# A change to a kernel

A Trainium2 kernel in raw Bass. Each change is traced through the code before it is run; then its result is given, and at the end why.

## The inputs

From the reference program:

~~~python
kernel_name = 'mk_decoder_postln_d1_seqx_r8_54f964'
~~~

The reference program's inputs, by name, type and shape:

~~~text
x: float32 [8, 128, 512]
ctx_4096: float32 [8, 128, 512]
L0_attn_w_qkv: float32 [512, 6144]
L0_attn_w_o: float32 [4096, 512]
L0_xattn_Wq: float32 [512, 4096]
L0_xattn_Wk: float32 [512, 1024]
L0_xattn_Wv: float32 [512, 1024]
L0_xattn_Wo: float32 [4096, 512]
L0_xattn_q_norm_w: float32 [128]
L0_xattn_k_norm_w: float32 [128]
L0_ffn_w1q: float32 [1376, 128]
L0_ffn_a1: float32 [2, 512]
L0_ffn_b1: float32 [1376, 2]
L0_ffn_w3q: float32 [1376, 128]
L0_ffn_a3: float32 [2, 512]
L0_ffn_b3: float32 [1376, 2]
L0_ffn_w2q: float32 [512, 344]
L0_ffn_a2: float32 [2, 1376]
L0_ffn_b2: float32 [512, 2]
~~~

## The kernel

This version passes the check below. Parts that the changes do not touch are left out, as marked.

~~~python
from contextlib import ExitStack
import numpy as np
import concourse.bass as bass
from concourse import mybir
F32 = mybir.dt.float32
F32R = mybir.dt.float32r
ACT = mybir.ActivationFunctionType
ALU = mybir.AluOpType
AX = mybir.AxisListType
P = 128
B = 8
S = 128
D = 512
NC = D // P
HD = 128
G = 8
HPG = 4
STEPS = G * B
TOK = B * S
HALF = TOK // 2
SCALE = float(HD) ** -0.5
RMS_EPS = 1e-6
LN_EPS = 1e-5
FF = 1376
QF = FF // 4
# ... lines 26 to 31 stand in the diff
def need(eng, sem, count):
    if isinstance(count, int) and count <= 0:
        return
    eng.wait_ge(sem, count)
def live(g, b, shift):
    return not isinstance(g, int) or 0 <= B * g + b + shift < STEPS
def build(nc, t):
    with ExitStack() as top:
        def alloc(scope, name, shape, dt=F32):
            return scope.enter_context(nc.sbuf_tensor(name, shape, dt))
        def sem(name):
            return top.enter_context(nc.semaphore(name))
        acc = alloc(top, "acc", [P, B, D])
        ident = alloc(top, "ident", [P, P])
# ... lines 46 to 55 left out
        ps = top.enter_context(nc.psum_tensor("ps", [P, 8, 512], F32))
        attn = ExitStack()
        xH = alloc(attn, "xH", [P, NC, TOK], F32R)
        xL = alloc(attn, "xL", [P, NC, TOK], F32R)
        cH = alloc(attn, "cH", [P, NC, TOK], F32R)
        cL = alloc(attn, "cL", [P, NC, TOK], F32R)
        QH = alloc(attn, "QH", [P, 2, HPG, HALF], F32R)
        QL = alloc(attn, "QL", [P, 2, HPG, HALF], F32R)
        KHL = alloc(attn, "KHL", [P, 2, 2, 2 * S], F32R)
        VH = alloc(attn, "VH", [P, 4, 2, HD], F32R)
        VL = alloc(attn, "VL", [P, 4, 2, HD], F32R)
        wqH = alloc(attn, "wqH", [P, HPG, NC, HD], F32R)
        wqL = alloc(attn, "wqL", [P, HPG, NC, HD], F32R)
        wkH = alloc(attn, "wkH", [P, NC, 2 * HD], F32R)
        wkL = alloc(attn, "wkL", [P, NC, 2 * HD], F32R)
        woH = alloc(attn, "woH", [P, HPG, D], F32R)
        woL = alloc(attn, "woL", [P, HPG, D], F32R)
        rawq = alloc(attn, "rawq", [P, 2, NC, HD])
        rawko = alloc(attn, "rawko", [P, HPG * D])
        pr = alloc(attn, "pr", [P, HPG, 2 * S])
        PH = alloc(attn, "PH", [P, 2, HPG * S], F32R)
        PL = alloc(attn, "PL", [P, 2, HPG * S], F32R)
        OH = alloc(attn, "OH", [P, 2, HPG * S], F32R)
# ... lines 79 to 92 left out
        sq = alloc(only2, "sq", [P, HALF])
        junk = alloc(only2, "junk", [P, 2, HD])
        kss = alloc(only2, "kss", [P, 2, 2])
        kms = alloc(only2, "kms", [P, 2])
        krs = alloc(only2, "krs", [P, 2])
        qms = alloc(only2, "qms", [P, HPG])
# ... lines 99 to 124 stand in the diff
        def pair(name):
            return [sem(f"{name}{a}") for a in range(2)]
        q_done, kv_done, kt_done, sc_done = pair("q_done"), pair("kv_done"), pair("kt_done"), pair("sc_done")
        pt_done, pv_done, o_done = pair("pt_done"), pair("pv_done"), pair("o_done")
        sq_done = sem("sq_done")
        act_kv, act_k, act_p, act_exp, act_q, act_o = (pair(n) for n in (
            "act_kv", "act_k", "act_p", "act_exp", "act_q", "act_o"))
        dve_v, dve_k, dve_max, dve_p, dve_rs, dve_q, dve_o, dve_y = (pair(n) for n in (
            "dve_v", "dve_k", "dve_max", "dve_p", "dve_rs", "dve_q", "dve_o", "dve_y"))
        dve_bias, dve_add, dve_nm, dve_qms = sem("dve_bias"), sem("dve_add"), sem("dve_nm"), sem("dve_qms")
        pool_p = pair("pool_p")
        pool_kms, pool_krs, pool_k, pool_q = sem("pool_kms"), sem("pool_krs"), sem("pool_k"), sem("pool_q")
        in_q = [sem(f"in_q{i}") for i in range(2)]
        in_kv, in_o, in_bias = sem("in_kv"), sem("in_o"), sem("in_bias")
        in_x = [sem(f"in_x{i}") for i in range(2 * NC)]
        in_acc, in_w = sem("in_acc"), sem("in_w")
        in_c = [sem(f"in_c{i}") for i in range(2)]
        act_wq, act_wkv, act_wo = sem("act_wq"), sem("act_wkv"), sem("act_wo")
        pool_wq, pool_wo, dve_wkv, dve_wo = sem("pool_wq"), sem("pool_wo"), sem("dve_wkv"), sem("dve_wo")
        act_x, dve_x, act_c, pool_c = sem("act_x"), sem("dve_x"), sem("act_c"), sem("pool_c")
        z_id, id_ok, half_ok, ones_ok, qkw_ok = sem("z_id"), sem("id_ok"), sem("half_ok"), sem("ones_ok"), sem("qkw_ok")
# ... lines 146 to 154 stand in the diff
        lora2_done, ff_tt2H, ff_tt2L = sem("lora2_done"), sem("ff_tt2H"), sem("ff_tt2L")
        ff_hsH, ff_hsL, down_done, ff_y = sem("ff_hsH"), sem("ff_hsL"), sem("down_done"), sem("ff_y")
        l3_bn, l3_mv, l3_ve, l3_rs, l3_ok, out_ok = (sem(n) for n in ("l3_bn", "l3_mv", "l3_ve", "l3_rs", "l3_ok", "out_ok"))
        def steps(eng, a, step, last):
            for s in range(-4, B):
                step(a, s // B, s % B)
            with eng.Fori(1, G - 1) as g:
                for b in range(B):
# ... lines 163 to 168 stand in the diff
        @block.sync
        def _(sp):
            def load_q(w, m, first=False):
                if not first:
                    need(sp, pool_wq, HPG * w + m - 1)
                sp.dma_start(rawq[:, m % 2], t["wq"][w, m]).then_inc(in_q[m % 2], 16)
# ... lines 175 to 185 left out
            for i in range(2 * NC):
                n, c = i // NC, i % NC
                cols = slice(n * HALF, (n + 1) * HALF)
# ... lines 189 to 212 left out
            def load_context(j):
                need(sp, pool_c, j - 1)
                sp.dma_start(rawc[:, j % 2], t["cT"][j // 2][:, (j % 2) * HALF:(j % 2 + 1) * HALF]).then_inc(in_c[j % 2], 16)
            load_context(0)
            load_context(1)
            group(0, G - 1, G - 1, True)
            for j in range(2, 2 * NC):
                load_context(j)
# ... lines 221 to 239 stand in the diff
            sp.wait_ge(out_ok, 16 * B)
        @block.tensor
        def _(pe):
            def parts(lH, lL, rH, rL):
                return ((lH, rH), (lH, rL), (lL, rH))
            def project_q(a, g, b):
                gq, half, m = q_block(g, b)
                n = B * g + b + 4
                s = B * g + b
# ... lines 249 to 256 stand in the diff
                    need(pe, dve_lnt, B)
# ... lines 258 to 264 stand in the diff
                need(pe, dve_qms, n)
                for i in range(HPG):
                    mm = pe.matmul(ps[:, B_T, i:i + 1], sq[:, i * S:(i + 1) * S], ones[:, :], start=i == 0,
                                   stop=i == HPG - 1, skip_group_check=True)
                mm.then_inc(sq_done, 1)
            def project_kv(a, g, b):
                s2 = B * g + b + 2
                bb_ = (b + 2) % B
                if bb_ == 0:
                    need(pe, dve_wkv, g + (b + 2) // B + G * a + 1)
                need(pe, dve_v[a], s2)
                if a == 0 and isinstance(g, int) and s2 == 0:
                    pe.wait_ge(dve_x, NC)
                if a == 1 and isinstance(g, int) and s2 == 0:
                    need(pe, pool_c, 2 * NC)
                    need(pe, dve_lnt, B)
                tiles = ((xH, xL),) if a == 0 else ((cH, cL), (xH, xL))
                for j, (sH, sL) in enumerate(tiles):
                    for c in range(NC):
                        tok = slice(bb_ * S, (bb_ + 1) * S)
                        for i, (l, r) in enumerate(parts(sH[:, c, tok], sL[:, c, tok], wkH[:, c, :], wkL[:, c, :])):
                            mm = pe.matmul(ps[:, B_P1, j * 2 * HD:(j + 1) * 2 * HD], l, r,
                                           start=c == 0 and i == 0, stop=c == NC - 1 and i == 2)
                mm.then_inc(kv_done[a], 1)
            def turn_keys(a, g, b):
                s1 = B * g + b + 1
                par = (b + 1) % 2
                if a == 0:
# ... lines 293 to 299 stand in the diff
                mm.then_inc(kt_done[a], 1)
            def scores(a, g, b):
                s = B * g + b
                half, tok = b // 4, slice((b % 4) * S, (b % 4 + 1) * S)
# ... lines 304 to 308 left out
                for h in range(HPG):
                    out = ps[:, B_S + h // 2, h % 2 * 256:h % 2 * 256 + 256]
                    if a == 0:
                        pe.matmul(out, QH[:, half, h, tok], KHL[:, b % 2, :, 0:n], start=True, stop=False,
                                  skip_group_check=True)
                        mm = pe.matmul(out[:, 0:n], QL[:, half, h, tok], KHL[:, b % 2, 0, 0:n], start=False, stop=True,
                                       skip_group_check=True)
# ... lines 316 to 329 left out
            def weigh_values(a, g, b):
# ... lines 331 to 335 left out
                for j in range(a + 1):
                    for i, (l, r) in enumerate(parts(VH[:, v, j], VL[:, v, j], PH[:, j, :], PL[:, j, :])):
                        mm = pe.matmul(ps[:, B_O, :], l, r, start=j == 0 and i == 0, stop=j == a and i == 2)
                mm.then_inc(pv_done[a], 1)
            def project_out(a, g, b):
# ... lines 341 to 344 left out
                for h in range(HPG):
# ... lines 346 to 348 left out
                    for i, (l, r) in enumerate(parts(OH[:, par, tok], OL[:, par, tok], woH[:, h], woL[:, h])):
                        mm = pe.matmul(ps[:, B_Y, :], l, r, start=h == 0 and i == 0, stop=h == HPG - 1 and i == 2)
                mm.then_inc(o_done[a], 1)
            def turn_norm(b):
                need(pe, ln_ok[0], b + 1)
                need(pe, dve_k[0], min(b + STEPS - 4 + 1, STEPS))
                need(pe, dve_q[0], STEPS)
                need(pe, dve_lnt, b)
# ... lines 357 to 369 stand in the diff
                if last and live(g, b, -2):
                    project_out(a, g, b)
                if live(g, b, -1):
# ... lines 373 to 375 left out
                if a == 1 and live(g, b, 4):
                    first = isinstance(g, int) and g < 0
                    if not first:
# ... lines 379 to 389 stand in the diff
            pe.wait_ge(id_ok, 1)
# ... lines 391 to 423 stand in the diff
                    cols = slice(k * P, k * P + rows)
                    tok = slice(n * HALF, (n + 1) * HALF)
                    need(pe, ff_mid, u - 1)
                    for i in range(2):
                        out = ps[0:rows, 2 * (u % 2) + i, :]
                        for j, (l, r) in enumerate(parts(wgH[:, i, cols], wgL[:, i, cols], xsH[:, tok], xsL[:, tok])):
# ... lines 430 to 438 stand in the diff
                tok = slice(b * S, (b + 1) * S)
                if b % 4 == 0:
                    need(pe, ff_hsL, 3 * (b // 4 + 1))
                    need(pe, ff_tt2L, b // 4 + 1)
                need(pe, ff_y, b - 1)
                for k in range(3):
                    rows = KT[k]
# ... lines 446 to 450 left out
        def _(act):
            def high(out, src, scale=1.0):
                return act.activation(out, src, ACT.Copy, scale=scale)
            def split_wq(w, m):
                need(act, in_q[m % 2], 16 * (2 * w + m // 2 + 1))
                high(wqH[:, m], rawq[:, m % 2]).then_inc(act_wq, 1)
            def split_wkv(w):
                need(act, in_kv, 16 * (w + 1))
                high(wkH[:, :, :], rawko[:, 0:NC * 2 * HD].rearrange("p (c n) -> p c n", c=NC)).then_inc(act_wkv, 1)
            def split_wo(w):
# ... lines 461 to 466 stand in the diff
                if live(g, b, 1):
                    need(act, kv_done[a], s + 2)
                    kv = ps[:, B_P1, 0:(a + 1) * 2 * HD].rearrange("p (j n) -> p j n", n=2 * HD)
                    v, par = (b + 1) % 4, (b + 1) % 2
                    high(VH[:, v, 0:a + 1], kv[:, :, HD:2 * HD])
                    if a == 0:
                        act.activation(kraw[:, par, 0:1], kv[:, :, 0:HD], ACT.Copy).then_inc(act_kv[0], 1)
# ... lines 474 to 488 left out
                if live(g, b, 0):
                    need(act, dve_max[a], s + 1)
                    half = b // 4
                    for h in range(HPG):
# ... lines 493 to 495 left out
                        else:
                            x = act.activation(pr[:, h, :], ps[:, B_S + h // 2, (h % 2) * 256:(h % 2 + 1) * 256], ACT.Exp,
                                               bias=nbias[:, h:h + 1], scale=qsc[:, half, h, b % 4:b % 4 + 1],
                                               accum_out=sums[:, h:h + 1])
                    x.then_inc(act_exp[a], 1)
# ... lines 501 to 510 stand in the diff
                    need(act, lnt_done, c + 1)
                    high(xH[:, :, c * S:(c + 1) * S], ps[:, B_P0, :].rearrange("p (c n) -> p c n", c=NC)).then_inc(act_lnt, 1)
                if live(g, b, -1):
# ... lines 514 to 519 stand in the diff
                if b == 6 and refill:
                    need(act, kv_done[a], s + 2)
                    split_wkv(w + 1)
                if live(g, b, 1):
                    need(act, kt_done[a], s + 2)
                    n, par = S * (a + 1), (b + 1) % 2
                    high(KHL[:, par, 0, 0:n], ps[:, B_P0, 0:n], 1.0 if a == 0 else qkw[:, 0:1]).then_inc(act_k[a], 1)
# ... lines 527 to 530 left out
            def split_x(n):
                for c in range(NC):
                    cols = slice(n * HALF, (n + 1) * HALF)
                    act.wait_ge(in_x[n * NC + c], 16)
                    high(xH[:, c, cols], xraw[:, c, cols]).then_inc(act_x, 1)
# ... lines 536 to 538 left out
            split_x(1)
            split_wq(0, 2)
            split_wq(0, 3)
# ... lines 542 to 562 stand in the diff
                    rows = KT[k % 3]
# ... lines 564 to 581 stand in the diff
                return dve.tensor_tensor(out, src, f32(hi), ALU.subtract)
            def split_wkv(w):
                need(dve, act_wkv, w + 1)
                low(wkL[:, :, :], rawko[:, 0:NC * 2 * HD].rearrange("p (c n) -> p c n", c=NC), wkH[:, :, :]).then_inc(dve_wkv, 1)
            def norm_stats(a, b):
                dve.bn_stats(bn6[:, b, :], acc[:, b, :]).then_inc(ln_bn[a], 1)
                need(dve, ln_bn[a], b + 1)
                dve.bn_aggr(mv[:, b, :], bn6[:, b, :]).then_inc(ln_mv[a], 1)
                need(dve, ln_mv[a], b + 1)
                dve.tensor_scalar(ve[:, b:b + 1], mv[:, b, 1:2], LN_EPS, None, ALU.add).then_inc(ln_ve[a], 1)
            def norm_apply(a, b):
# ... lines 593 to 598 stand in the diff
                if live(g, b, 1):
                    need(dve, act_kv[a], s + 2)
                    kv = ps[:, B_P1, 0:(a + 1) * 2 * HD].rearrange("p (j n) -> p j n", n=2 * HD)
                    v = (b + 1) % 4
                    low(VL[:, v, 0:a + 1], kv[:, :, HD:2 * HD], VH[:, v, 0:a + 1]).then_inc(dve_v[a], 1)
                if live(g, b, 0):
# ... lines 605 to 617 left out
                    else:
# ... lines 619 to 624 left out
                        dve.tensor_tensor(nbias[:, :], nmax[:, :], qsc[:, b // 4, :, b % 4], ALU.mult).then_inc(dve_max[1], 1)
                if live(g, b, -1):
                    need(dve, act_p[a], s)
                    for j in range(a + 1):
                        x = low(PL[:, j], ps[:, B_T + j, :], PH[:, j])
# ... lines 630 to 635 stand in the diff
                        low(woL[:, h], rawko[:, h * D:(h + 1) * D], woH[:, h]).then_inc(dve_wo, 1)
                if live(g, b, 0):
                    need(dve, act_exp[a], s + 1)
                    need(dve, pool_p[a], s)
                    dve.reciprocal(rsum[:, :], sums[:, :]).then_inc(dve_rs[a], 1)
                if live(g, b, 4):
# ... lines 642 to 651 stand in the diff
                    low(xL[:, :, c * S:(c + 1) * S], ps[:, B_P0, :].rearrange("p (c n) -> p c n", c=NC),
                        xH[:, :, c * S:(c + 1) * S]).then_inc(dve_lnt, 1)
# ... lines 654 to 664 stand in the diff
                if isinstance(g, int) and s - 2 >= STEPS - B and live(g, b, -2):
                    need(dve, dve_y[a], s - 1)
                    norm_stats(a, s - 2 - (STEPS - B))
                if a == 1 and live(g, b, 4):
                    need(dve, sq_done, s + 5)
                    need(dve, pool_q, s + 4)
                    dve.tensor_scalar(qms[:, :], ps[:, B_T, 0:HPG], HD * RMS_EPS, None, ALU.add).then_inc(dve_qms, 1)
                if live(g, b, 1):
                    need(dve, act_k[a], s + 2)
                    n, par = S * (a + 1), (b + 1) % 2
                    if a == 0:
                        low(KHL[:, par, 1, 0:n], ps[:, B_P0, 0:n], KHL[:, par, 0, 0:n]).then_inc(dve_k[0], 1)
                    else:
                        dve.scalar_tensor_tensor(out=KHL[:, par, 1, 0:n], in0=ps[:, B_P0, 0:n], scalar=qkw[:, 0:1],
                                                 in1=f32(KHL[:, par, 0, 0:n]), op0=ALU.mult, op1=ALU.subtract).then_inc(dve_k[1], 1)
            def split_x(n):
                for c in range(NC):
                    cols = slice(n * HALF, (n + 1) * HALF)
                    need(dve, act_x, n * NC + c + 1)
                    low(xL[:, c, cols], xraw[:, c, cols], xH[:, c, cols]).then_inc(dve_x, 1)
# ... lines 685 to 742 stand in the diff
                    dve.tensor_tensor(acc[:, b, :], ps[:, 6 + b % 2, :], acc[:, b, :], ALU.add).then_inc(ff_y, 1)
                    need(dve, ff_y, b + 1)
                    dve.bn_stats(bn6[:, b, :], acc[:, b, :]).then_inc(l3_bn, 1)
# ... lines 746 to 748 left out
                    dve.tensor_scalar(ve[:, b:b + 1], mv[:, b, 1:2], LN_EPS, None, ALU.add).then_inc(l3_ve, 1)
# ... lines 750 to 755 left out
        def _(pool):
            def low(out, src, hi):
                return pool.tensor_tensor(out, src, f32(hi), ALU.subtract)
# ... lines 759 to 761 left out
            def step(a, g, b):
# ... lines 763 to 792 left out
                if a == 1 and live(g, b, 4):
                    _, half, m = q_block(g, b)
# ... lines 795 to 808 left out
            for m in range(HPG):
                split_wq(0, m)
# ... lines 811 to 819 stand in the diff
                    rows = KT[k % 3]
                    need(pool, ff_mid, u + 1)
                    src = mid[0:rows, u % 3]
                    out = hs[0:rows, k % 3]
                    if k < 3:
                        if n == 1:
                            need(pool, ff_hsL, k + 1)
                        pool.tensor_copy(out, src).then_inc(ff_hs, 1)
# ... lines 828 to 833 left out
def kernel(x, ctx_4096, L0_attn_w_qkv, L0_attn_w_o, L0_xattn_Wq, L0_xattn_Wk, L0_xattn_Wv, L0_xattn_Wo,
# ... lines 835 to 838 left out
    def arr(v):
        return np.asarray(v)
# ... lines 841 to 853 left out
    def hidden_tiles(w):
        out = np.zeros(w.shape[:-1] + (NT, P), w.dtype)
        for k in range(NT):
# ... lines 857 to 878 stand in the diff
    t = {n: nc.dram_tensor(f"in_{n}", v.shape, F32, kind="ExternalInput").ap() for n, v in data.items()}
    t["out"] = nc.dram_tensor("out", (B, S, D), F32, kind="ExternalOutput").ap()
# ... lines 881 to 883 left out
~~~

## The check

Each version is built for the chip and then run in the instruction-level simulator with its race detector on. The run must end, and the outputs must be finite and agree with the reference within bounds. A version can fail by a data race, a semaphore race, a deadlock, NaN or inf, wrong values, a read of memory that it has not written, or a refusal by the build. The simulator fills memory that was never written with NaN and refuses most reads of bytes that still belong to an earlier tile.

## Change 1, to the kernel above

~~~diff
--- before.py
+++ after.py
@@ -26,6 +26,10 @@
 KT = [128, 128, QF - 256]
 NT = 4 * len(KT)
 LORA = 0.5
+FF_STEPS = {STEPS: (0, 1, 2, 3), STEPS + 1: (4, 5)}
+FF_XS = {STEPS - 2: (0, 1), STEPS - 1: (2, 3), STEPS: (4, 5), STEPS + 1: (6,), STEPS + 2: (7,)}
+FF_TURN = {1: 6, 3: 7}
+FF_LORA = 6
 B_S, B_T, B_O, B_Y, B_P0, B_P1 = 0, 2, 4, 5, 6, 7
 def f32(ap):
     return ap.bitcast(F32)
@@ -99,26 +103,30 @@
         qsc = alloc(only2, "qsc", [P, 2, HPG, HPG])
         only2.close()
         attn.close()
-        x2T = alloc(top, "x2T", [P, NC, TOK])
-        xs = alloc(top, "xs", [P, B, P])
-        xsH = alloc(top, "xsH", [P, TOK], F32R)
-        xsL = alloc(top, "xsL", [P, TOK], F32R)
         wraw = alloc(top, "wraw", [P, 2, NT * P])
         wgH = alloc(top, "wgH", [P, 2, NT * P], F32R)
         wgL = alloc(top, "wgL", [P, 2, NT * P], F32R)
-        braw = alloc(top, "braw", [P, 2, NT * P])
-        bb = alloc(top, "bb", [P, 2, NT * P], F32R)
-        apad = alloc(top, "apad", [P, NC, P])
         w2raw = alloc(top, "w2raw", [P, 3, D])
         w2H = alloc(top, "w2H", [P, 3, D], F32R)
         w2L = alloc(top, "w2L", [P, 3, D], F32R)
-        a2pad = alloc(top, "a2pad", [P, NT, P])
+        apad = alloc(top, "apad", [P, NC, P])
+        xs = alloc(top, "xs", [P, B, P])
+        tt = alloc(top, "tt", [P, TOK], F32R)
+        x2T = alloc(top, "x2T", [P, NC, TOK])
+        xsH = alloc(top, "xsH", [P, TOK], F32R)
+        xsL = alloc(top, "xsL", [P, TOK], F32R)
+        tt2 = alloc(top, "tt2", [P, TOK], F32R)
         b2raw = alloc(top, "b2raw", [P, D])
         bb2 = alloc(top, "bb2", [P, D], F32R)
-        tt = alloc(top, "tt", [P, TOK], F32R)
-        tt2 = alloc(top, "tt2", [P, TOK], F32R)
+        braw = alloc(top, "braw", [P, 2, NT * P])
+        bb = alloc(top, "bb", [P, 2, NT * P], F32R)
+        a2raw = alloc(top, "a2raw", [P, NT, P])
+        a2A = alloc(top, "a2A", [P, NT, P], F32R)
+        a2B = alloc(top, "a2B", [P, NT, P], F32R)
         gate = alloc(top, "gate", [P, 2, HALF])
         mid = alloc(top, "mid", [P, 3, HALF])
+        midH = alloc(top, "midH", [P, 2, HALF], F32R)
+        midL = alloc(top, "midL", [P, 2, HALF], F32R)
         hs = alloc(top, "hs", [P, 3, HALF])
         hsH = alloc(top, "hsH", [P, 3, TOK], F32R)
         hsL = alloc(top, "hsL", [P, 3, TOK], F32R)
@@ -146,9 +154,9 @@
         ln_bn, ln_mv, ln_ve, ln_rs, ln_ok = pair("ln_bn"), pair("ln_mv"), pair("ln_ve"), pair("ln_rs"), pair("ln_ok")
         lnt_done, act_lnt, dve_lnt = sem("lnt_done"), sem("act_lnt"), sem("dve_lnt")
         in_ff = [sem(f"in_ff{i}") for i in range(7)]
-        zero_b = sem("zero_b")
         ff_xs, ff_t_done, ff_x2T, ff_xsH, ff_xsL = sem("ff_xs"), sem("ff_t_done"), sem("ff_x2T"), sem("ff_xsH"), sem("ff_xsL")
         ff_wH, ff_wL, ff_w2H, ff_w2L = sem("ff_wH"), sem("ff_wL"), sem("ff_w2H"), sem("ff_w2L")
+        zero_a2, ff_a2H, ff_a2L, ff_midH, ff_midL = (sem(n) for n in ("zero_a2", "ff_a2H", "ff_a2L", "ff_midH", "ff_midL"))
         ff_bH, ff_bL, ff_b2H, ff_b2L = sem("ff_bH"), sem("ff_bL"), sem("ff_b2H"), sem("ff_b2L")
         lora_done, ff_ttH, ff_ttL = sem("lora_done"), sem("ff_ttH"), sem("ff_ttL")
         up_done, ff_gate, ff_mid, ff_hs = sem("up_done"), sem("ff_gate"), sem("ff_mid"), sem("ff_hs")
@@ -163,6 +171,10 @@
                     step(a, g, b)
             for s in range(STEPS - B, last):
                 step(a, s // B, s % B)
+        def q_bank(g, b):
+            return (B_P0, B_Y, B_O, B_S)[b - 4] if isinstance(g, int) and g < 0 else B_P0
+        def turn_banks(b):
+            return (B_P0, B_P1) if b % 2 == 0 or b == 7 else (B_S, B_S + 1)
         def q_block(g, b):
             return g + (b + 4) // B, (b + 4) // 4 % 2, b % 4
         block = top.enter_context(nc.Block())
@@ -221,19 +233,18 @@
             with sp.Fori(G, 2 * G - 1) as w:
                 group(1, w, w, True)
             group(1, 2 * G - 1, G - 1, False)
-            need(sp, o_done[1], STEPS)
-            need(sp, dve_y[1], STEPS)
-            need(sp, zero_b, 1)
+            need(sp, kv_done[1], STEPS)
             for i in range(2):
                 sp.dma_start(wraw[:, i], t["w13"][i]).then_inc(in_ff[i], 16)
+            for i in range(2):
+                sp.dma_start(braw[:, i], t["b13"][i]).then_inc(in_ff[3], 16)
             sp.dma_start(apad[:, :, :], t["apad"]).then_inc(in_ff[2], 16)
-            for q in range(4):
-                for i in range(2):
-                    sp.dma_start(braw[32 * q + 2 * i:32 * q + 2 * i + 2, i, :], t["b13"][i]).then_inc(in_ff[3], 16)
-                sp.dma_start(b2raw[32 * q:32 * q + 2, :], t["b2T"]).then_inc(in_ff[4], 16)
-            sp.dma_start(a2pad[:, :, :], t["a2pad"]).then_inc(in_ff[5], 16)
             for k in range(3):
                 sp.dma_start(w2raw[0:KT[k], k, :], t["w2T"][128 * k:128 * k + KT[k], :]).then_inc(in_ff[6], 16)
+            need(sp, sc_done[1], STEPS)
+            sp.dma_start(b2raw[:, :], t["b2T"]).then_inc(in_ff[4], 16)
+            need(sp, o_done[1], STEPS)
+            sp.dma_start(a2raw[:, :, :], t["a2pad"]).then_inc(in_ff[5], 16)
             for b in range(B):
                 need(sp, l3_ok, b + 1)
                 sp.dma_start(t["out"][b], acc[:, b, :]).then_inc(out_ok, 16)
@@ -249,8 +260,8 @@
                 if half == 0:
                     need(pe, pool_wq, HPG * (gq + G * a) + m + 1)
                 need(pe, dve_k[a], s + 1)
-                if isinstance(g, int) and s < 0:
-                    need(pe, dve_q[a], n)
+                if isinstance(g, int) and n == 4:
+                    need(pe, dve_q[a], 4)
                 if a == 0 and isinstance(g, int) and n in (0, 4):
                     pe.wait_ge(dve_x, NC * (1 + half))
                 if a == 1 and isinstance(g, int) and n in (0, 4):
@@ -258,7 +269,7 @@
                 for c in range(NC):
                     for i, (l, r) in enumerate(parts(wqH[:, m, c], wqL[:, m, c], xH[:, c, half * HALF:(half + 1) * HALF],
                                                      xL[:, c, half * HALF:(half + 1) * HALF])):
-                        mm = pe.matmul(ps[:, B_P0, :], l, r, start=c == 0 and i == 0, stop=c == NC - 1 and i == 2)
+                        mm = pe.matmul(ps[:, q_bank(g, b), :], l, r, start=c == 0 and i == 0, stop=c == NC - 1 and i == 2)
                 mm.then_inc(q_done[a], 1)
             def square_sums(n):
                 need(pe, act_q[1], n + 1)
@@ -293,7 +304,10 @@
                     need(pe, act_kv[0], s1 + 1)
                 else:
                     need(pe, pool_k, s1 + 1)
-                need(pe, dve_q[a], B * g + b + 5 if live(g, b, 4) else STEPS)
+                if isinstance(g, int) and g < 0:
+                    need(pe, dve_q[a], 1)
+                else:
+                    need(pe, dve_q[a], B * g + b + 5 if live(g, b, 4) else STEPS)
                 for j in range(a + 1):
                     src = kraw[:, par, 0] if a == 0 else kn[:, j]
                     mm = pe.transpose(ps[:, B_P0, j * S:(j + 1) * S], src, ident[:, :])
@@ -357,13 +371,39 @@
                 for c in range(NC):
                     mm = pe.transpose(ps[:, B_P0, c * P:(c + 1) * P], acc[:, b, c * P:(c + 1) * P], ident[:, :])
                 mm.then_inc(lnt_done, 1)
+            def turn_x2(b):
+                need(pe, ff_xs, b + 1)
+                if b == 0:
+                    need(pe, dve_k[1], STEPS)
+                    need(pe, dve_v[1], STEPS)
+                    need(pe, act_exp[1], STEPS)
+                need(pe, ff_xsL, b - 1 if b < 7 else b)
+                one, two = turn_banks(b)
+                for c in range(NC):
+                    pe.transpose(ps[:, one, c * P:(c + 1) * P], acc[:, b, c * P:(c + 1) * P], ident[:, :])
+                pe.transpose(ps[:, two, 0:P], xs[:, b, :], ident[:, :]).then_inc(ff_t_done, 1)
+            def lora_in(n):
+                pe.wait_ge(in_ff[2], 16)
+                need(pe, ff_x2T, B // 2 * (n + 1))
+                need(pe, dve_o[1] if n == 0 else dve_y[1], STEPS)
+                for c in range(NC):
+                    mm = pe.matmul(ps[:, B_O + n, :], apad[:, c, :], x2T[:, c, n * HALF:(n + 1) * HALF],
+                                   start=c == 0, stop=c == NC - 1)
+                mm.then_inc(lora_done, 1)
             def step(a, g, b):
+                static = isinstance(g, int)
+                s = B * g + b
                 if live(g, b, 0):
                     scores(a, g, b)
                 if live(g, b, -1):
                     turn_probs(a, g, b)
+                if static and s == -2:
+                    project_kv(a, g, b)
                 if live(g, b, 4):
                     project_q(a, g, b)
+                if a == 1 and static:
+                    for c in FF_STEPS.get(s, ()):
+                        turn_x2(c)
                 if a == 0 and isinstance(g, int) and B * g + b >= STEPS - 4:
                     turn_norm(B * g + b - (STEPS - 4))
                 last = isinstance(g, int) and B * g + b >= STEPS - 4
@@ -379,11 +419,13 @@
                         square_sums(B * g + b + 4)
                     elif b > 4:
                         square_sums(b - 5)
+                if static and s == -1:
+                    project_kv(a, g, b)
                 if live(g, b, 1):
                     if a == 0 and isinstance(g, int) and STEPS - 4 <= B * g + b:
                         need(pe, dve_lnt, B * g + b - (STEPS - 4) + 1)
                     turn_keys(a, g, b)
-                if live(g, b, 2):
+                if live(g, b, 2) and not (static and s < 0):
                     project_kv(a, g, b)
                 if a == 1 and isinstance(g, int) and (g, b) == (-1, B - 1):
                     square_sums(3)
@@ -391,33 +433,25 @@
             pe.wait_ge(ones_ok, 1)
             steps(pe, 0, step, STEPS + 4)
             steps(pe, 1, step, STEPS + 2)
-            for b in range(B):
-                need(pe, ln_ok[1], b + 1)
-                need(pe, ff_xs, b + 1)
-                need(pe, ff_x2T, 2 * (b - 1))
-                need(pe, ff_xsL, b - 1)
-                for c in range(NC):
-                    pe.transpose(ps[:, b % 2, c * P:(c + 1) * P], acc[:, b, c * P:(c + 1) * P], ident[:, :])
-                pe.transpose(ps[:, 2 + b % 2, 0:P], xs[:, b, :], ident[:, :]).then_inc(ff_t_done, 1)
-            pe.wait_ge(in_ff[2], 16)
-            for n in range(2):
-                need(pe, ff_x2T, 8 + 8 * n)
-                for c in range(NC):
-                    mm = pe.matmul(ps[:, 4 + n, :], apad[:, c, :], x2T[:, c, n * HALF:(n + 1) * HALF],
-                                   start=c == 0, stop=c == NC - 1)
-                mm.then_inc(lora_done, 1)
-            pe.wait_ge(in_ff[5], 16)
+            lora_in(0)
             pe.wait_ge(ff_wL, 2)
             pe.wait_ge(ff_bL, 2)
-            pe.wait_ge(ff_xsL, B)
-            def lora2(n, k):
+            def lora2(u):
+                n, k = u // NT, u % NT
                 rows = KT[k % 3]
-                need(pe, ff_mid, n * NT + k + 1)
-                mm = pe.matmul(ps[:, 4 + n, :], a2pad[0:rows, k, :], mid[0:rows, (n * NT + k) % 3, :],
-                               start=k == 0, stop=k == NT - 1)
-                mm.then_inc(lora2_done, 1)
+                need(pe, ff_midL, u + 1)
+                if u == 0:
+                    pe.wait_ge(ff_a2L, 1)
+                for i, (l, r) in enumerate(((a2A, midH), (a2B, midL))):
+                    x = pe.matmul(ps[:, B_O + n, :], l[0:rows, k, :], r[0:rows, u % 2, :],
+                                  start=k == 0 and i == 0, stop=False, skip_group_check=True)
+                if k < NT - 1:
+                    x.then_inc(lora2_done, 1)
+                else:
+                    x.then_inc(lora2_done, 1)
             for n in range(2):
                 need(pe, ff_ttL, n + 1)
+                need(pe, ff_xsL, B // 2 * (n + 1))
                 for k in range(NT):
                     u = n * NT + k
                     rows = KT[k % 3]
@@ -430,9 +464,14 @@
                             pe.matmul(out, l, r, start=j == 0, stop=False)
                         mm = pe.matmul(out, bb[:, i, cols], tt[:, tok], start=False, stop=True)
                     mm.then_inc(up_done, 1)
-                    if k >= 1:
-                        lora2(n, k - 1)
-                lora2(n, NT - 1)
+                    if u >= 2:
+                        lora2(u - 2)
+                    if u in FF_TURN:
+                        turn_x2(FF_TURN[u])
+                    if u == FF_LORA:
+                        lora_in(1)
+            lora2(2 * NT - 2)
+            lora2(2 * NT - 1)
             pe.wait_ge(ff_w2L, 1)
             pe.wait_ge(ff_b2L, 1)
             for b in range(B):
@@ -461,6 +500,12 @@
                 need(act, in_o, 16 * (w + 1))
                 for h in range(HPG):
                     high(woH[:, h], rawko[:, h * D:(h + 1) * D]).then_inc(act_wo, 1)
+            def take_x2(b):
+                one, two = turn_banks(b)
+                need(act, ff_t_done, b + 1)
+                act.activation(x2T[:, :, b * S:(b + 1) * S], ps[:, one, :].rearrange("p (c n) -> p c n", c=NC),
+                               ACT.Copy).then_inc(ff_x2T, 1)
+                high(xsH[:, b * S:(b + 1) * S], ps[:, two, 0:P]).then_inc(ff_xsH, 1)
             def step(a, g, b):
                 s = B * g + b
                 w = g + G * a
@@ -501,10 +546,10 @@
                 if live(g, b, 4):
                     _, half, m = q_block(g, b)
                     need(act, q_done[a], s + 5)
-                    x = high(QH[:, half, m], ps[:, B_P0, :], SCALE if a == 0 else 1.0)
+                    x = high(QH[:, half, m], ps[:, q_bank(g, b), :], SCALE if a == 0 else 1.0)
                     if a == 1:
                         need(act, sq_done, s + 4)
-                        x = act.activation(sq[:, :], ps[:, B_P0, :], ACT.Square)
+                        x = act.activation(sq[:, :], ps[:, q_bank(g, b), :], ACT.Square)
                     x.then_inc(act_q[a], 1)
                 if a == 0 and isinstance(g, int) and s >= STEPS - 4:
                     c = s - (STEPS - 4)
@@ -514,6 +559,17 @@
                     need(act, pv_done[a], s)
                     need(act, o_done[a], s - 2)
                     high(OH[:, (b - 1) % 2], ps[:, B_O, :]).then_inc(act_o[a], 1)
+                if a == 1 and isinstance(g, int):
+                    for c in FF_STEPS.get(s, ()):
+                        take_x2(c)
+                    if s in (STEPS - 1, STEPS):
+                        i = s - (STEPS - 1)
+                        act.wait_ge(in_ff[i], 16)
+                        high(wgH[:, i], wraw[:, i]).then_inc(ff_wH, 1)
+                    if s == STEPS:
+                        act.wait_ge(in_ff[3], 16 * 2)
+                        for i in range(2):
+                            high(bb[:, i], braw[:, i]).then_inc(ff_bH, 1)
                 refill = not isinstance(g, int) or (0 <= g < G and w + 1 < 2 * G)
                 if b < 4 and refill:
                     split_wq(w + 1, b)
@@ -542,21 +598,22 @@
             steps(act, 0, step, STEPS + 4)
             act.wait_ge(qkw_ok, 1)
             steps(act, 1, step, STEPS + 2)
-            for i in range(2):
-                act.wait_ge(in_ff[i], 16)
-                high(wgH[:, i], wraw[:, i]).then_inc(ff_wH, 1)
-            for b in range(B):
-                need(act, ff_t_done, b + 1)
-                act.activation(x2T[:, :, b * S:(b + 1) * S], ps[:, b % 2, :].rearrange("p (c n) -> p c n", c=NC),
-                               ACT.Copy).then_inc(ff_x2T, 2)
-                high(xsH[:, b * S:(b + 1) * S], ps[:, 2 + b % 2, 0:P]).then_inc(ff_xsH, 1)
-                if b == 2:
-                    act.wait_ge(in_ff[3], 16 * 8)
-                    for i in range(2):
-                        high(bb[:, i], braw[:, i]).then_inc(ff_bH, 1)
-            for n in range(2):
+            def lora_high(n):
                 need(act, lora_done, n + 1)
-                high(tt[:, n * HALF:(n + 1) * HALF], ps[:, 4 + n, :], LORA).then_inc(ff_ttH, 1)
+                high(tt[:, n * HALF:(n + 1) * HALF], ps[:, B_O + n, :], LORA).then_inc(ff_ttH, 1)
+            def split_mid(u):
+                rows = KT[u % NT % 3]
+                need(act, ff_mid, u + 1)
+                need(act, lora2_done, u - 1)
+                high(midH[0:rows, u % 2], mid[0:rows, u % 3]).then_inc(ff_midH, 1)
+            def finish(n):
+                cols = slice(n * HALF, (n + 1) * HALF)
+                for k in range(3):
+                    need(act, ff_hs, n * NT + 9 + k + 1)
+                    high(hsH[0:KT[k], k, cols], hs[0:KT[k], k, :]).then_inc(ff_hsH, 1)
+                need(act, lora2_done, NT * (n + 1))
+                high(tt2[:, cols], ps[:, B_O + n, :], LORA).then_inc(ff_tt2H, 1)
+            lora_high(0)
             for n in range(2):
                 for k in range(NT):
                     u = n * NT + k
@@ -564,18 +621,31 @@
                     need(act, up_done, u + 1)
                     need(act, ff_mid, u - 1)
                     act.activation(gate[0:rows, u % 2], ps[0:rows, 2 * (u % 2), :], ACT.Silu).then_inc(ff_gate, 1)
-                need(act, lora2_done, NT * (n + 1))
-                high(tt2[:, n * HALF:(n + 1) * HALF], ps[:, 4 + n, :], LORA).then_inc(ff_tt2H, 1)
-                for k in range(3):
-                    need(act, ff_hs, n * NT + 9 + k + 1)
-                    high(hsH[0:KT[k], k, n * HALF:(n + 1) * HALF], hs[0:KT[k], k, :]).then_inc(ff_hsH, 1)
-                if n == 0:
-                    act.wait_ge(in_ff[6], 16 * 3)
-                    for k in range(3):
-                        x = high(w2H[0:KT[k], k], w2raw[0:KT[k], k])
-                    x.then_inc(ff_w2H, 1)
-                    act.wait_ge(in_ff[4], 16 * 4)
-                    high(bb2[:, :], b2raw[:, :]).then_inc(ff_b2H, 1)
+                    if u == 0:
+                        act.wait_ge(in_ff[5], 16)
+                        act.wait_ge(zero_a2, 1)
+                        high(a2A[:, :, :], a2raw[:, :, :])
+                        wide = [v[:, :, :].rearrange("p k (q c) -> p k q c", q=4) for v in (a2B, a2raw)]
+                        for q in range(4):
+                            x = high(wide[0][:, :, q, 0:2], wide[1][:, :, q, 0:2])
+                        x.then_inc(ff_a2H, 1)
+                    if u >= 1:
+                        split_mid(u - 1)
+                    if u in FF_TURN:
+                        take_x2(FF_TURN[u])
+                    if u == FF_LORA:
+                        lora_high(1)
+                    if u == 8:
+                        act.wait_ge(in_ff[6], 16 * 3)
+                        for j in range(3):
+                            x = high(w2H[0:KT[j], j], w2raw[0:KT[j], j])
+                        x.then_inc(ff_w2H, 1)
+                        act.wait_ge(in_ff[4], 16)
+                        high(bb2[:, :], b2raw[:, :]).then_inc(ff_b2H, 1)
+                    if u == NT + 2:
+                        finish(0)
+            split_mid(2 * NT - 1)
+            finish(1)
         @block.vector
         def _(dve):
             def low(out, src, hi):
@@ -593,6 +663,9 @@
                 need(dve, ln_rs[a], b + 1)
                 dve.tensor_scalar(acc[:, b, :], acc[:, b, :], mv[:, b, 0:1], rstd[:, b:b + 1],
                                   ALU.subtract, ALU.mult).then_inc(ln_ok[a], 1)
+            def take_xs(b):
+                need(dve, ff_xsH, b + 1)
+                low(xsL[:, b * S:(b + 1) * S], ps[:, turn_banks(b)[1], 0:P], xsH[:, b * S:(b + 1) * S]).then_inc(ff_xsL, 1)
             def step(a, g, b):
                 s = B * g + b
                 w = g + G * a
@@ -630,6 +703,11 @@
                     x.then_inc(dve_p[a], 1)
                 if isinstance(g, int) and s - 3 >= STEPS - B and live(g, b, -3):
                     norm_apply(a, s - 3 - (STEPS - B))
+                if a == 1 and isinstance(g, int):
+                    for c in FF_XS.get(s, ()):
+                        need(dve, ln_ok[1], c + 1)
+                        dve.tensor_reduce(xs[:, c, :], acc[:, c, :].rearrange("p (c f) -> p f c", c=NC), AX.X,
+                                          ALU.add).then_inc(ff_xs, 1)
                 if b == 2 and live(g, b, -2):
                     for h in range(2):
                         need(dve, act_wo, HPG * w + h + 1)
@@ -642,10 +720,10 @@
                     _, half, m = q_block(g, b)
                     need(dve, act_q[a], s + 5)
                     if a == 0:
-                        dve.scalar_tensor_tensor(out=QL[:, half, m], in0=ps[:, B_P0, :], scalar=SCALE, in1=f32(QH[:, half, m]),
+                        dve.scalar_tensor_tensor(out=QL[:, half, m], in0=ps[:, q_bank(g, b), :], scalar=SCALE, in1=f32(QH[:, half, m]),
                                                  op0=ALU.mult, op1=ALU.subtract).then_inc(dve_q[0], 1)
                     else:
-                        low(QL[:, half, m], ps[:, B_P0, :], QH[:, half, m]).then_inc(dve_q[1], 1)
+                        low(QL[:, half, m], ps[:, q_bank(g, b), :], QH[:, half, m]).then_inc(dve_q[1], 1)
                 if a == 0 and isinstance(g, int) and s >= STEPS - 4:
                     c = s - (STEPS - 4)
                     need(dve, act_lnt, c + 1)
@@ -654,11 +732,27 @@
                 if live(g, b, -1):
                     need(dve, act_o[a], s)
                     low(OL[:, (b - 1) % 2], ps[:, B_O, :], OH[:, (b - 1) % 2]).then_inc(dve_o[a], 1)
+                if a == 1 and isinstance(g, int):
+                    for c in FF_STEPS.get(s, ()):
+                        take_xs(c)
+                    if s in (STEPS - 1, STEPS):
+                        i = s - (STEPS - 1)
+                        need(dve, ff_wH, i + 1)
+                        low(wgL[:, i], wraw[:, i], wgH[:, i]).then_inc(ff_wL, 1)
+                    if s == STEPS:
+                        for i in range(2):
+                            need(dve, ff_bH, i + 1)
+                            for q in (1, 3):
+                                r = slice(32 * q, 32 * q + 32)
+                                x = low(bb[r, i], braw[r, i], bb[r, i])
+                            x.then_inc(ff_bL, 1)
                 refill = not isinstance(g, int) or (0 <= g < G and w + 1 < 2 * G)
                 if b == 6 and refill:
                     split_wkv(w + 1)
                 if live(g, b, -2):
                     bb_ = (b - 2) % B
+                    if a == 0 and isinstance(g, int) and s == 2:
+                        dve.wait_ge(in_acc, 16)
                     need(dve, o_done[a], s - 1)
                     need(dve, dve_y[a], s - 2)
                     dve.tensor_tensor(acc[:, bb_, :], ps[:, B_Y, :], acc[:, bb_, :], ALU.add).then_inc(dve_y[a], 1)
@@ -685,58 +779,62 @@
             split_x(0)
             split_wkv(0)
             split_x(1)
-            dve.wait_ge(in_acc, 16)
             steps(dve, 0, step, STEPS + 4)
             dve.wait_ge(in_w, 32)
             dve.tensor_tensor(qkw[:, :], qw[:, :], kw[:, :], ALU.mult).then_inc(qkw_ok, 1)
             dve.wait_ge(qkw_ok, 1)
             steps(dve, 1, step, STEPS + 3)
-            for b in range(B):
-                need(dve, ln_ok[1], b + 1)
-                dve.tensor_reduce(xs[:, b, :], acc[:, b, :].rearrange("p (c f) -> p f c", c=NC), AX.X, ALU.add).then_inc(ff_xs, 1)
-            for i in range(2):
-                need(dve, ff_wH, i + 1)
-                low(wgL[:, i], wraw[:, i], wgH[:, i]).then_inc(ff_wL, 1)
-            for b in range(B):
-                need(dve, ff_xsH, b + 1)
-                low(xsL[:, b * S:(b + 1) * S], ps[:, 2 + b % 2, 0:P], xsH[:, b * S:(b + 1) * S]).then_inc(ff_xsL, 1)
-            for i in range(2):
-                need(dve, ff_bH, i + 1)
-                for q in (1, 3):
-                    r = slice(32 * q, 32 * q + 32)
-                    x = low(bb[r, i], braw[r, i], bb[r, i])
-                x.then_inc(ff_bL, 1)
-            for n in range(2):
-                need(dve, ff_ttH, n + 1)
+            def lora_low(n, out, hi_done, lo_done):
+                need(dve, hi_done, n + 1)
                 cols = slice(n * HALF, (n + 1) * HALF)
-                dve.scalar_tensor_tensor(out=tt[64:128, cols], in0=ps[64:128, 4 + n, :], scalar=LORA, in1=f32(tt[64:128, cols]),
-                                         op0=ALU.mult, op1=ALU.subtract).then_inc(ff_ttL, 1)
+                dve.scalar_tensor_tensor(out=out[64:128, cols], in0=ps[64:128, B_O + n, :], scalar=LORA,
+                                         in1=f32(out[64:128, cols]), op0=ALU.mult, op1=ALU.subtract).then_inc(lo_done, 1)
+            def split_mid(u):
+                rows = KT[u % NT % 3]
+                need(dve, ff_midH, u + 1)
+                low(midL[0:rows, u % 2], mid[0:rows, u % 3], midH[0:rows, u % 2]).then_inc(ff_midL, 1)
+            def finish(n):
+                cols = slice(n * HALF, (n + 1) * HALF)
+                for k in range(3):
+                    need(dve, ff_hsH, n * 3 + k + 1)
+                    low(hsL[0:KT[k], k, cols], hs[0:KT[k], k, :], hsH[0:KT[k], k, cols]).then_inc(ff_hsL, 1)
+                lora_low(n, tt2, ff_tt2H, ff_tt2L)
+            lora_low(0, tt, ff_ttH, ff_ttL)
             for n in range(2):
                 for k in range(NT):
                     u = n * NT + k
                     rows = KT[k % 3]
                     need(dve, ff_gate, u + 1)
-                    need(dve, lora2_done, u - 2)
                     need(dve, ff_hs, u - 2)
+                    need(dve, ff_midL, u - 2)
                     dve.tensor_tensor(mid[0:rows, u % 3], ps[0:rows, 2 * (u % 2) + 1, :], gate[0:rows, u % 2],
                                       ALU.mult).then_inc(ff_mid, 1)
-                for k in range(3):
-                    need(dve, ff_hsH, n * 3 + k + 1)
-                    cols = slice(n * HALF, (n + 1) * HALF)
-                    low(hsL[0:KT[k], k, cols], hs[0:KT[k], k, :], hsH[0:KT[k], k, cols]).then_inc(ff_hsL, 1)
-                need(dve, ff_tt2H, n + 1)
-                dve.scalar_tensor_tensor(out=tt2[64:128, cols], in0=ps[64:128, 4 + n, :], scalar=LORA,
-                                         in1=f32(tt2[64:128, cols]), op0=ALU.mult, op1=ALU.subtract).then_inc(ff_tt2L, 1)
-                if n == 0:
-                    need(dve, ff_w2H, 1)
-                    for k in range(3):
-                        x = low(w2L[0:KT[k], k], w2raw[0:KT[k], k], w2H[0:KT[k], k])
-                    x.then_inc(ff_w2L, 1)
-                    need(dve, ff_b2H, 1)
-                    for q in (1, 3):
-                        r = slice(32 * q, 32 * q + 32)
-                        x = low(bb2[r, :], b2raw[r, :], bb2[r, :])
-                    x.then_inc(ff_b2L, 1)
+                    if u == 0:
+                        need(dve, ff_a2H, 1)
+                        wide = [v[:, :, :].rearrange("p k (q c) -> p k q c", q=4) for v in (a2A, a2raw)]
+                        for q in range(4):
+                            x = low(wide[0][:, :, q, 2:4], wide[1][:, :, q, 2:4], wide[0][:, :, q, 2:4])
+                        x.then_inc(ff_a2L, 1)
+                    if u >= 1:
+                        split_mid(u - 1)
+                    if u in FF_TURN:
+                        take_xs(FF_TURN[u])
+                    if u == FF_LORA:
+                        lora_low(1, tt, ff_ttH, ff_ttL)
+                    if u == 8:
+                        need(dve, ff_w2H, 1)
+                        for j in range(3):
+                            x = low(w2L[0:KT[j], j], w2raw[0:KT[j], j], w2H[0:KT[j], j])
+                        x.then_inc(ff_w2L, 1)
+                        need(dve, ff_b2H, 1)
+                        for q in (1, 3):
+                            r = slice(32 * q, 32 * q + 32)
+                            x = low(bb2[r, :], b2raw[r, :], bb2[r, :])
+                        x.then_inc(ff_b2L, 1)
+                    if u == NT + 2:
+                        finish(0)
+            split_mid(2 * NT - 1)
+            finish(1)
             for b in range(B + 1):
                 if b < B:
                     need(dve, down_done, b + 1)
@@ -811,9 +909,7 @@
             steps(pool, 0, step, STEPS + 4)
             steps(pool, 1, step, STEPS + 2)
             pool.wait_ge(o_done[1], STEPS)
-            pool.wait_ge(dve_y[1], STEPS)
-            pool.memset(braw[:, :, :], 0.0)
-            pool.memset(b2raw[:, :], 0.0).then_inc(zero_b, 1)
+            pool.memset(f32(a2B[:, :, :]), 0.0).then_inc(zero_a2, 1)
             for n in range(2):
                 for k in range(NT):
                     u = n * NT + k
@@ -857,22 +953,27 @@
             at = k // 3 * QF + k % 3 * P
             out[..., k, :KT[k % 3]] = w[..., at:at + KT[k % 3]]
         return out
+    def rows(w, i):
+        out = np.zeros((4, 32, w.shape[1]), w.dtype)
+        out[:, 2 * i:2 * i + 2] = w
+        return out.reshape(P, -1)
     def copies(*factors):
         out = np.zeros((factors[0].shape[1], 4, 32), factors[0].dtype)
         for i, f in enumerate(factors):
             out[:, :, 2 * i:2 * i + 2] = f.T[:, None, :]
         return out.reshape(-1, P)
     w13 = np.stack([hidden_tiles(arr(w).T).reshape(P, NT * P) for w in (L0_ffn_w1q, L0_ffn_w3q)])
-    b13 = np.stack([hidden_tiles(arr(w).T).reshape(2, NT * P) for w in (L0_ffn_b1, L0_ffn_b3)])
+    b13 = np.stack([rows(hidden_tiles(arr(w).T).reshape(2, NT * P), i) for i, w in enumerate((L0_ffn_b1, L0_ffn_b3))])
+    b2T = rows(arr(L0_ffn_b2).T, 0) + rows(arr(L0_ffn_b2).T, 1)
     apad = copies(arr(L0_ffn_a1), arr(L0_ffn_a3)).reshape(NC, P, P).transpose(1, 0, 2)
-    a2pad = hidden_tiles(copies(arr(L0_ffn_a2)).T).transpose(2, 1, 0)
+    a2pad = hidden_tiles(copies(arr(L0_ffn_a2), arr(L0_ffn_a2)).T).transpose(2, 1, 0)
     data = {
         "xT": arr(x).reshape(TOK, D).T.reshape(NC, P, TOK), "x": arr(x).transpose(1, 0, 2),
         "cT": arr(ctx_4096).reshape(TOK, D).T.reshape(NC, P, TOK),
         "wq": wq, "wkv": wkv, "wo": wo, "bias": bias,
         "qw": arr(L0_xattn_q_norm_w).reshape(P, 1), "kw": arr(L0_xattn_k_norm_w).reshape(P, 1),
         "w13": w13, "b13": b13, "apad": apad, "a2pad": a2pad,
-        "w2T": arr(L0_ffn_w2q).T, "b2T": arr(L0_ffn_b2).T,
+        "w2T": arr(L0_ffn_w2q).T, "b2T": b2T,
     }
     data = {n: np.ascontiguousarray(v) for n, v in data.items()}
     nc = bacc.Bacc("TRN2", target_bir_lowering=False, num_devices=1)
~~~

### Trace

1. The diff, hunk by hunk.
- Constants: `FF_STEPS`, `FF_XS`, `FF_TURN`, `FF_LORA` place feed-forward work inside attention steps 62 to 66 and trips `u`.
- Allocations after `attn.close()`: a new order, plus `a2raw`, `a2A`, `a2B`, `midH`, `midL`.
- Semaphores: `zero_b` goes; `zero_a2`, `ff_a2H/L`, `ff_midH/L` come.
- `q_bank`, `turn_banks`: the prologue's q blocks use banks 6, 5, 4, 0; x2 turns use 6/7 or 0/1.
- Sync: feed-forward loads move up, behind `kv_done[1]`, then `sc_done[1]`, then `o_done[1]`.
- PE: prologue waits and order, `turn_x2`, `lora_in`, delayed `lora2`.
- ACT and DVE: `take_x2`, `take_xs`, weight splits inside steps, `split_mid`, `finish`; the `in_acc` wait moves to s == 2.
- Pool: one memset, of `a2B`.
- Host: `b13` and `b2T` are padded to 128 rows, and `a2pad` takes `a2` twice.

2. Attention layout, in KiB per partition from the start of the `attn` region. The lines from `xH` to `OH` are printed without a gap. `xH` is 4·1024·4 bytes = 16, so `xH` 0–16, `xL` 16–32, `cH` 32–48, `cL` 48–64. `QH` is 2·4·512·4 = 16, so 64–80, and `QL` 80–96. `KHL` is 2·2·256·4 = 4: 96–100. `VH` is 4·2·128·4 = 4: 100–104. `VL` 104–108, `wqH` 108–116, `wqL` 116–124, `wkH` 124–128, `wkL` 128–132, `woH` 132–140, `woL` 140–148, `rawq` 148–152, `rawko` 152–160.

3. The new buffers take the freed region after `only2.close()` and `attn.close()`. In the new order: `wraw` 2·12·128·4 = 12, so 0–12; `wgH` 12–24; `wgL` 24–36; `w2raw`, `w2H`, `w2L` 36–54; `apad` 54–56; `xs` 56–60; `tt` 60–64. Then `x2T` 64–80, `xsH` 80–84, `xsL` 84–88, `tt2` 88–92, `b2raw` 92–94, `bb2` 94–96. Then `braw` 96–108, `bb` 108–120, `a2raw` 120–126, `a2A` 126–132, `a2B` 132–138, `gate` 138–142, `mid` 142–148, `midH` 148–152. The group boundaries at 64 and 96 fall exactly on the ends of `cL` and `QL`, which supports reading this as reuse from the bottom upward.

4. Are the loads behind `need(sp, kv_done[1], STEPS)` confined to dead bytes? `wraw`, `apad` and `w2raw` lie within 0–56, over x and context, whose readers are the projections. The last kv projection is PE step s = 61 (s2 = 63), and the last q projection, s = 59, precedes it in PE order. The Trainium skill on TensorE says matmuls complete in program order, so `kv_done[1]` = 64 covers both. Those three are closed.

5. `braw` is the fourth load there: `sp.dma_start(braw[:, i], t["b13"][i]).then_inc(in_ff[3], 16)`. It covers 96–108, which is `KHL`, `VH` and `VL` whole. Are these dead when `kv_done[1]` reaches 64? ACT at s = 62 runs `need(act, kv_done[a], s + 2)`, that is 64, and then `high(VH[:, v, 0:a + 1], ...)` with v = 63 % 4 = 3. The same increment releases both the DMA and this write. DVE then writes `VL` slot 3, behind `act_kv[1]` = 64. ACT writes `KHL[:, 1]` for step 63 after `kt_done[1]` = 64, later still.

6. Could another wait hold the DMA back? The sync queue issues the two `wraw` halves and then both `braw` halves, with no `need` between them. `need(sp, sc_done[1], STEPS)` stands after `w2raw`, and `need(sp, o_done[1], STEPS)` after `b2raw`. The removed block held `o_done[1]`, `dve_y[1]` and `zero_b` before every load, so those waits no longer cover `braw`. A preceding `group(1, 2 * G - 1, ...)` is partly unseen, but it feeds weights already needed by the last projection; nothing printed there waits on `pv_done`.

7. Could the readers be ordered instead, after the DMA? Scores for steps 62 and 63 read `KHL`; `weigh_values` for 61 to 63 reads `VH` and `VL`. The only printed waits on `in_ff[3]` sit on ACT at s == STEPS (`act.wait_ge(in_ff[3], 16 * 2)`), after ACT's V write at s = 62. Hence no edge runs either way between the `braw` write and the V and K accesses. The Trainium skill on the big picture describes engines as independent processors synchronised only by semaphores, so this is a data race.

8. The remaining overlays. `b2raw` lies in `QL` (92–94) and follows `sc_done[1]` = 64, which closes it. `a2raw` lies over `wqL` and `wkH` and follows `o_done[1]`. `bb` over `wqH`/`wqL` is written by ACT at s = 64, after `in_ff[3]`, hence after the last projections. `a2B` over `woH` is cleared by Pool after `o_done[1]`. `x2T` over `QH` is written after `ff_t_done`, which follows the last scores in PE order. `xs` over `cL` is written by DVE at s = 62, after its `act_kv[1]` ≥ 64 wait, so the context has been read.

9. Prologue banks: n = 0..3 use 6, 5, 4, 0, all distinct, so the dropped per-block `dve_q` wait looks risky only at reuse. Block n = 4 returns to bank 6 behind `need(pe, dve_q[a], 4)`. `turn_keys` at s = -1 reuses bank 6 behind `dve_q` ≥ 1, which is the read of block 0. Scores at s = 0 reuse bank 0; its waits are in unprinted lines.

10. Deadlock before the race? PE projects kv at s = -1 before `turn_keys`, waiting `dve_v[a]` = 1, which needs `kv_done` = 1 from s = -2: available. `in_ff[3]` gets 2·16 = 32, matching its wait. `in_acc` moves to s == 2, the first printed read of `acc` (`live(g, b, -2)`). At u = 2 `lora2(0)` waits `ff_midL` = 1, set at DVE trip 1, whose `ff_gate` = 2 needs `up_done` = 2. No cycle shows.

11. The `mid` ring: `need(dve, ff_midL, u - 2)` and `ff_hs` guard slot u % 3, and `midH` is guarded by `lora2_done` ≥ u - 1. At u = 2, slot 0 of `midH` waits for `lora2` 0. These hold.

12. Weighing: the one fault found is the early `braw` load over live `KHL`, `VH` and `VL`. It is unordered on every schedule, because one increment releases both writers. Overwritten keys or values could also give wrong numbers, but only later in the run. The forecast is that the race detector reports a data race between the `braw` DMA and the last cross-attention steps.

Verdict before the run: it fails with a data race (chance of passing: 4 in 100).

### Result

The version failed with a data race.

~~~text
RaceCondition: Single-core race (core 0)
WRITE(braw) without proper synchronization with prior op READ(KHL) which is DVE instruction #1435, but this WRITE is only synchronized with DVE instructions through #1427. The current op is SDMA packets on HWDGE queue of SP (qSPDynamicHW) engines 0,1,2,3,4,5,6,7,8,9,10,11,12,13,14,15 (#125 on engine 0).
Prior Instruction I-7548 : DVE TensorScalarPtr wait:S[act_k1]>=63 out=[dt.float32r@KHL_set+256:[[1024, 128], [1, 256]]] in=[dt.float32@ps_set+3072:[[4096, 128], [1, 256]], dt.float32@qkw_set:[[1, 128], [1, 1]], dt.float32@KHL_set:[[1024, 128], [1, 256]]] op0=AluOpType.mult reverse0=False op1=AluOpType.subtract reverse1=False apply_transpose=False is_tensor_scalar_addr=False is_scalar_tensor_tensor=True is_tensor_tensor_scan=False negate_second_output=False  update:S[dve_k1]++1
Current Instruction I-239 :  SP DMACopy out=[dt.float32@braw_set:[[3072, 128], [1, 1536]]] in=[dt.float32@in_b13_set:[[1536, 128], [1, 1536]]] queue=qSPDynamicHW mode=Copy oob_is_err=True cce_op=AluOpType.bypass single_packet=False ant_dge_precooked=True  update:S[in_ff3]+=16
~~~

## Trying a fix

Steps 5 to 7 found it: I-239 writes `braw` unordered with DVE #1435, I-7548's `KHL` read. `pv_done[1]` = 64 must precede the load; `o_done[1]` would deadlock. Printed waits also cycle at step 64: `turn_x2(2)` precedes weighing 63, whose `pv_done` must precede `ff_xsL` = 1.

~~~diff
--- before.py
+++ after.py
@@ -27,5 +27,5 @@
 NT = 4 * len(KT)
 LORA = 0.5
-FF_STEPS = {STEPS: (0, 1, 2, 3), STEPS + 1: (4, 5)}
+FF_STEPS = {STEPS: (0, 1), STEPS + 1: (2, 3, 4, 5)}
 FF_XS = {STEPS - 2: (0, 1), STEPS - 1: (2, 3), STEPS: (4, 5), STEPS + 1: (6,), STEPS + 2: (7,)}
 FF_TURN = {1: 6, 3: 7}
@@ -237,6 +237,4 @@
             for i in range(2):
                 sp.dma_start(wraw[:, i], t["w13"][i]).then_inc(in_ff[i], 16)
-            for i in range(2):
-                sp.dma_start(braw[:, i], t["b13"][i]).then_inc(in_ff[3], 16)
             sp.dma_start(apad[:, :, :], t["apad"]).then_inc(in_ff[2], 16)
             for k in range(3):
@@ -244,4 +242,7 @@
             need(sp, sc_done[1], STEPS)
             sp.dma_start(b2raw[:, :], t["b2T"]).then_inc(in_ff[4], 16)
+            need(sp, pv_done[1], STEPS)
+            for i in range(2):
+                sp.dma_start(braw[:, i], t["b13"][i]).then_inc(in_ff[3], 16)
             need(sp, o_done[1], STEPS)
             sp.dma_start(a2raw[:, :, :], t["a2pad"]).then_inc(in_ff[5], 16)
~~~

The last weighing follows the last scores on PE, so `pv_done[1]` = 64 closes `KHL`, `VH` and `VL`. ACT already waits for that count before `in_ff[3]`, so the load adds no cycle. Moving turns 2 and 3 to step 65 lets weighing 63 run after turns 0 and 1, which need no `ff_xsL`. Counts and buffer sizes stay. The remaining risk is in left-out waits and bank reuse at the new turns. Chance of passing: 80 in 100.

The patched version passed the check.

The run confirms that the patched version passes, though not on a chip. The patch cures the race, and gives up starting the `braw` load before the last weighing, and turns 2 and 3 at step 64. No run tested the `FF_STEPS` hunk alone, so the deadlock is not proven. Nor was a load behind `o_done[1]` run. In the patched order the printed lines bear that deadlock out: at step 65 PE's `turn_x2(4)`, ahead of the last `project_out`, needs `take_xs(2)`, which DVE reaches only after its step-64 wait on `ff_bH`, and so after the `braw` load. "Printed waits also cycle" says too much: the `weigh_values` call, likely after `turn_x2`, is in left-out lines.

## Why change 1 failed

A write over reused bytes must be ordered, directly or through other waits, after their last access by every engine. The rule comes from the message and the code. Before the change, `need(sp, o_done[1], STEPS)`, `need(sp, dve_y[1], STEPS)` and `need(sp, zero_b, 1)` stood in front of every feed-forward load. A chip could be harmed too: the Trainium skill on the big picture synchronises engines only by semaphores, so the DMA could replace keys still to be used (not run).

The trace in hindsight. Steps 3 and 5 to 7 decided it. The message names DVE's split of block 62, an access that step 7 did not single out.

Step 10 is doubtful at "No cycle shows". At s = 64 PE's `turn_x2(2)` needs `ff_xsL` >= 1. That comes from `take_xs(0)` after `take_x2(0)`, which ACT places behind `pv_done[1]` >= 64. The `weigh_values` call giving that count stands, likely, in the left-out lines after `turn_x2`: a deadlock (not run, the race came first). Step 12's "the one fault found" would fall with it. The patched version avoids that cycle by making turns 2 and 3 at step 65.

Step 9's bank 0 doubt rested on left-out lines; the patched version keeps those banks and passed.

To carry over. When loads into reused memory are moved earlier, map old and new buffers byte by byte, and check that the remaining waits cover, directly or through other waits, the last access by every engine, including splits of already projected blocks. When work is inserted into pipelined steps, follow its waits through each engine's order within the same step.
